# A change to a kernel

A Trainium2 kernel in raw Bass. Each change is traced through the code before it is run; then its result is given, and at the end why.

## The inputs

From the reference program:

~~~python
kernel_name = 'mk_prb_d1_jaxref_r4_513f70'
~~~

The reference program's inputs, by name, type and shape:

~~~text
L0_attn_x: float32 [1, 2048, 512]
L0_attn_slope_rate: float32 [16, 1, 1]
L0_attn_W_qkvu: float32 [2048, 512]
L0_attn_W_out: float32 [512, 512]
L0_ffn_w_router: float32 [512]
L0_ffn_wq: float32 [512, 2048]
L0_ffn_bq: float32 [2048]
L0_ffn_wk: float32 [512, 1024]
L0_ffn_bk: float32 [1024]
L0_ffn_wv: float32 [512, 1024]
L0_ffn_bv: float32 [1024]
L0_ffn_wo: float32 [2048, 512]
L0_ffn_w_gate: float32 [512, 2048]
L0_ffn_w_up: float32 [512, 2048]
L0_ffn_w_down: float32 [2048, 512]
L0_ffn_ln1_w: float32 [512]
L0_ffn_ln2_w: float32 [512]
~~~

## The kernel

This version passes the check below. Parts that the changes do not touch are left out, as marked.

~~~python
import concourse.bass as bass
from concourse import mybir
from contextlib import ExitStack
P = 128
N_TOK, DM = 2048, 512
NH, DH = 16, 32
NK = DM // P
GROUP = 256
G = N_TOK // GROUP
CH = GROUP // P
N_TILES = N_TOK // P
SEL = N_TOK // 8
NS = SEL // P
FH, FKV, FD = 16, 8, 128
FF = 2048
NPROJ = 8
PER_SLOT = NPROJ // CH
XT_AHEAD = 4
LN_AHEAD = 5
NX = 3
NBASE = 6
def build(nc, x, WT, WoT, s_hid, s_row, s_head, w_router, wq, bq, wk, bk, wv, bv, wo, w_gate, w_up,
# ... lines 23 to 25 left out
    V, S, T, Q = nc.vector, nc.scalar, nc.tensor, nc.gpsimd
# ... lines 27 to 32 left out
    with ctx:
        def sb(name, shape, dt=f32, c=ctx):
            return c.enter_context(nc.sbuf_tensor(name, shape, dt))
        ident = sb("ident", [P, P])
        tri = sb("tri", [P, P], bf16)
        below = sb("below", [P, P], bf16)
        above = sb("above", [P, P], bf16)
        ones_sq = sb("ones_sq", [P, P], bf16)
# ... lines 41 to 51 left out
        score_all, n_ge, n_gt, n_eq, rank, chosen, place, before = (col(N_TILES) for _ in range(8))
        stats = sb("stats", [P, NX, 6])
        mv = sb("mv", [P, NX, 2])
        chosen_b = sb("chosen_b", [P, N_TILES], bf16)
        tok2 = sb("tok2", [P, N_TILES, 2], bf16)
# ... lines 57 to 62 stand in the diff
        Woh, Wol = (sb(n, [P, NK, DM], f32r, ca) for n in ("Woh", "Wol"))
        xTh, xTl = (sb(n, [P, 2, NK, GROUP], f32r, ca) for n in ("xTh", "xTl"))
        KT, QT, UT = (sb(n, [P, 2, NK, GROUP], f32, ca) for n in ("KT", "QT", "UT"))
        VT = sb("VT", [P, 2, CH, DM], f32, ca)
        BASE = sb("BASE", [P, NBASE, DM], f32, ca)
        kh, kl, qh, ql = (sb(n, [P, NK, P], f32r, ca) for n in ("kh", "kl", "qh", "ql"))
        qdec, uo, sq = (sb(n, [P, NK, P], f32, ca) for n in ("qdec", "uo", "sq"))
        uoh, uol = (sb(n, [P, NK, P], f32r, ca) for n in ("uoh", "uol"))
        kdec = sb("kdec", [P, DM], f32, ca)
# ... lines 72 to 76 left out
        state, state_dec, kv_new = (sb(n, [P, NK, P], f32, ca) for n in ("state", "state_dec", "kv_new"))
        BM = sb("BM", [P, P], f32, ca)
# ... lines 79 to 85 left out
        one_hot = s_bc.bitcast(bf16).rearrange("p (n s) -> p n s", n=N_TILES)
        lag = R[:, 0, 0:P]
        ahead = R[:, 0, P:2 * P]
        cb = ExitStack()
# ... lines 90 to 93 left out
        tab = sb("tab", [P, NS * 2 * FD], f32, cb)
        CS = sb("CS", [P, 2, SEL], f32, cb)
        bvb = sb("bvb", [P, FKV * FD], f32, cb)
        bqk = sb("bqk", [P, FKV + FH], f32, cb)
        ln12 = sb("ln12", [P, 2, NK], f32, cb)
        causal = sb("causal", [P, 3 * P], f32, cb)
# ... lines 100 to 106 stand in the diff
        rope1, rope2 = (sb(n, [P, 2, SEL], f32, cb) for n in ("rope1", "rope2"))
        staged = sb("staged", [P, 2, 2 * SEL], f32, cb)
        SM, PR = (sb(n, [P, 3 * P], f32, cb) for n in ("SM", "PR"))
        PN = sb("PN", [P, 2, 3 * P], f32, cb)
# ... lines 111 to 117 stand in the diff
        sel_score, gate, sumsq, sd_s, r_s = (fsmall[:, 16 + 2 * n:18 + 2 * n] for n in range(5))
        scrap = staged[:, 0, :]
        def wide(w):
            return lambda i: w.rearrange("(k p) n -> p k n", p=P)[:, :, i * DM:(i + 1) * DM]
        def tall(w):
# ... lines 123 to 143 stand in the diff
        def sems(names):
            return [ctx.enter_context(nc.semaphore(n)) for n in names.split()]
        class Chain:
            def __init__(self, eng, done):
                self.eng, self.done, self.n = eng, done, 0
            def link(self, ins):
                self.n += 1
                ins.then_inc(self.done, 1)
                self.eng.wait_ge(self.done, self.n)
        x_in = sems("x_in_0 x_in_1 x_in_2")
        const_in, sbc_in, score_out = sems("const_in sbc_in score_out")
        w_raw = sems("w_raw_k w_raw_q w_raw_v w_raw_u w_raw_o")
        stored = sems("stored_even stored_odd")
        raw_in = sems("raw_in_even raw_in_odd")
        part_in, picked, scattered = sems("part_in picked scattered")
        consts, slopes_ok, iota_ok, masks_ok, tok_ok, lag_ok = sems("consts slopes_ok iota_ok masks_ok tok_ok lag_ok")
        decays_ok, dec_ok, bm_ok, causal_ok = sems("decays_ok dec_ok bm_ok causal_ok")
        w_hi, w_lo, w_lo_pool = sems("w_hi w_lo w_lo_pool")
# ... lines 162 to 175 stand in the diff
        g_ps, u_ps, sg_ok, mt_ok, mt_hi, mt_lo = sems("g_ps u_ps sg_ok mt_ok mt_hi mt_lo")
        down_ps, delta_ok = sems("down_ps delta_ok")
        def last_use(b):
            if b < 0:
                return unit_ps, 0
            k, i = order[b][0], int(order[b][1])
# ... lines 182 to 191 left out
        def _(sp):
# ... lines 193 to 201 left out
            def store(N):
                sp.wait_ge(final_ok, N + 1)
                sp.dma_start(out_t[N], R[:, N % 2, :]).then_inc(stored[N % 2], 16)
# ... lines 205 to 210 left out
            for N in slots_of_chunks:
# ... lines 212 to 214 left out
                if M < N_TILES:
                    if M + 2 < N_TILES and M + 2 > NX + 1:
                        load_x(M + 2)
                    if M % 4 == 3:
                        sp.wait_ge(score_ok, M + 1)
# ... lines 220 to 225 left out
                if N == N_TILES - CH:
                    sp.wait_ge(proj_ps, NPROJ * G)
# ... lines 228 to 231 left out
                    sp.dma_start(ln12[:, 0, :], ln1).then_inc(part_in, 16)
                    sp.dma_start(ln12[:, 1, :], ln2).then_inc(part_in, 16)
# ... lines 234 to 243 left out
        def _(act):
# ... lines 245 to 262 left out
            def evacuate(tile):
# ... lines 264 to 266 left out
                if j == 0:
# ... lines 268 to 272 left out
                    if name == "V":
                        act.wait_ge(w_lo_pool, 1), act.wait_ge(pv_ps, used), act.wait_ge(kv_ps, used)
# ... lines 275 to 280 left out
                S.activation(dst, B[2 + tile % 2][:], ACT.Silu if name in "KQ" else ACT.Copy).then_inc(proj_sb, 1)
            def split_high(N):
                act.wait_ge(proj_sb, NPROJ * (N // CH) + 4)
                act.wait_ge(s_ps, 2 * N), act.wait_ge(k_lo, N), act.wait_ge(q_lo, N)
                cols = slice(N % CH * P, (N % CH + 1) * P)
                S.activation(kh[:], KT[:, N // CH % 2, :, cols], ACT.Copy).then_inc(k_hi, 1)
                S.activation(qh[:], QT[:, N // CH % 2, :, cols], ACT.Copy).then_inc(q_hi, 1)
            def rms_sd(N):
                act.wait_ge(rms_ps, N + 1)
                act.wait_ge(final_ok, N)
                S.activation(sd_o, B[7][:, 0:1], ACT.Sqrt, scale=1.0 / DM, bias=eps_rms).then_inc(sd_o_ok, 1)
            def decay_tables(part):
# ... lines 293 to 296 left out
                if part:
# ... lines 298 to 300 left out
                    S.activation(KD[:], KD[:], ACT.Exp, scale=age).then_inc(decays_ok, 1)
            def block_hi(b):
                act.wait_ge(raw_in[b % 2], 16 * (b // 2 + 1))
                act.wait_ge(*last_use(b - 3))
                S.activation(whi[b % 3][:], raw[b % 2][:], ACT.Copy).then_inc(fw_hi, 1)
# ... lines 306 to 310 left out
            for N in slots_of_chunks:
# ... lines 312 to 330 left out
                if N + XT_AHEAD < N_TILES:
                    xt_high(N + XT_AHEAD)
                if tiles and N != -1:
                    evacuate(tiles[2])
                if N == -2:
# ... lines 336 to 341 stand in the diff
                    S.activation(sq[:], tiles4(B[4][:]), ACT.Square).then_inc(sq_ok, 1)
                    act.wait_ge(out_ps, N), act.wait_ge(uo_lo, N)
                    S.activation(uoh[:], uo[:], ACT.Copy).then_inc(uo_hi, 1)
                if tiles:
# ... lines 346 to 367 stand in the diff
                    return
                act.wait_ge(unit_ps, u + 1)
                if u >= 2:
                    act.wait_ge(staged_ok, u - 1)
                for i in range(2):
                    head = 4 * int(k[1]) + 2 * p + i + (FKV if k[0] == "Q" else 0)
# ... lines 374 to 383 left out
            def unit_high(u):
                act.wait_ge(staged_ok, u + 1)
# ... lines 386 to 395 stand in the diff
                    unit_high(u - 1)
                if u % 2:
                    block_hi(u // 2 + 3)
            unit_high(before_heads - 1)
            S.activation(gate, sel_score, ACT.Exp, scale=-1.0).then_inc(gate_ok, 1)
            for h in range(STEPS):
# ... lines 402 to 407 left out
                if 1 <= h <= FH:
                    act.wait_ge(pt_ps, h)
                    if h >= 3:
                        act.wait_ge(ot_ps, h - 2)
                    S.activation(PTh[:, (h - 1) % 2, :], B[4][:, 0:3 * P], ACT.Copy).then_inc(pt_hi, 1)
                if 2 <= h <= FH + 1:
                    act.wait_ge(ot_ps, h - 1)
# ... lines 415 to 422 stand in the diff
                    block_hi(block_of[split_after[h]])
# ... lines 424 to 430 stand in the diff
                    act.wait_ge(g_ps, m + 1)
                    if m >= 2:
                        act.wait_ge(mt_ok, m - 1)
                    S.activation(sg[:, m % 2, :], B[m % 2][:], ACT.Silu).then_inc(sg_ok, 1)
                block_hi(block_of[f"G{j}"] + 3) if block_of[f"G{j}"] + 3 < len(order) else None
                for p in range(2):
                    m = 2 * j + p
                    act.wait_ge(mt_ok, m + 1)
                    S.activation(QRh[:, 2 * m:2 * m + 2, :].rearrange("p h m -> p (h m)"), staged[:, m % 2, :],
                                 ACT.Copy).then_inc(mt_hi, 1)
# ... lines 441 to 444 left out
        def _(dve):
            ch = Chain(dve, dve_chain)
# ... lines 447 to 455 left out
            def ln_norm(M):
# ... lines 457 to 461 left out
                V.tensor_scalar(XN[:, s, :], X[:, s, :], mv[:, s, 0:1], rstd[:, s:s + 1], ALU.subtract,
                                ALU.mult).then_inc(xn_ok, 1)
            def router(M):
                dve.wait_ge(const_in, 64), dve.wait_ge(xn_ok, M + 1)
                V.tensor_tensor_reduce(out=kv_new[:].rearrange("p k m -> p (k m)"), in0=XN[:, M % NX, :], in1=wr_b[:],
                                       scale=1.0, scalar=0.0, op0=ALU.mult, op1=ALU.add,
                                       accum_out=score_all[:, M:M + 1]).then_inc(score_ok, 1)
            def xt_low(M):
                at = slice(M % CH * P, (M % CH + 1) * P)
                dve.wait_ge(xt_hi, M + 1)
                V.tensor_tensor(xTl[:, M // CH % 2, :, at], tiles4(B[5][:]), xTh[:, M // CH % 2, :, at].bitcast(f32),
                                ALU.subtract).then_inc(xt_lo, 1)
            def weights_lo(n):
# ... lines 475 to 478 left out
                V.tensor_tensor(dst, src, hi.bitcast(f32), ALU.subtract).then_inc(w_lo, 1)
            def rank_tokens(first, last):
                if first == 0:
                    dve.wait_ge(sbc_in, 16), dve.wait_ge(score_ok, N_TILES)
# ... lines 483 to 498 left out
                V.tensor_scalar(chosen_b[:], rank, float(SEL), None, ALU.is_lt).then_inc(rank_ok, 1)
            def place_tokens():
                dve.wait_ge(cnt_ps, 1), dve.wait_ge(rank_ok, 1)
                ch.link(V.tensor_copy(n_gt, B[5][:, N_TILES:2 * N_TILES]))
                ch.link(V.tensor_tensor_scan(before, n_gt, n_ge, 0.0, ALU.add, ALU.bypass))
                ch.link(V.tensor_tensor(before, before, n_gt, ALU.subtract))
                ch.link(V.tensor_tensor(place, B[5][:, 0:N_TILES], before, ALU.add))
                ch.link(V.tensor_scalar(n_eq, chosen, -float(N_TOK), float(N_TOK), ALU.mult, ALU.add))
                ch.link(V.tensor_tensor(place, place, n_eq, ALU.add))
                for n in range(N_TILES):
                    ins = V.tensor_scalar(one_hot[:, n, :], slots[:], place[:, n:n + 1], None, ALU.is_equal)
                ins.then_inc(oh_ok, 1)
            def token_indices():
                dve.wait_ge(idx_ps, 1)
                ch.link(V.tensor_copy(idx_f[:], B[5][:, 0:2 * NS]))
                for t in range(NS):
                    ins = V.scalar_tensor_tensor(out=idx[:, t:t + 1], in0=idx_f[:, 2 * t + 1:2 * t + 2],
# ... lines 516 to 537 stand in the diff
                dve.wait_ge(stored[N % 2], 16 * (N // 2))
                dve.wait_ge(base_ok, N + 1)
                V.scalar_tensor_tensor(out=R[:, N % 2, :], in0=B[7][:], scalar=r_o, in1=BASE[:, N % NBASE, :],
                                       op0=ALU.mult, op1=ALU.add).then_inc(final_ok, 1)
# ... lines 542 to 551 left out
            V.tensor_scalar(nshid, shid, -1.0, None, ALU.mult).then_inc(slopes_ok, 1)
            dve.wait_ge(iota_ok, 3)
            V.tensor_scalar(lag, lag, 0.0, None, ALU.max).then_inc(lag_ok, 1)
            for M in range(NX):
                router(M)
                dve.wait_ge(score_ok, M + 1)
            ch.link(V.memset(BM[:], 0.0))
            for r in range(4):
                V.memset(BM[DH * r:DH * r + DH, DH * r:DH * r + DH], 1.0)
            V.memset(state[:], 0.0).then_inc(bm_ok, 1)
            dve.wait_ge(bm_ok, 1)
            for N in slots_of_chunks:
                M = N + LN_AHEAD
                if M < N_TILES:
# ... lines 566 to 577 stand in the diff
                    router(M)
                    if N < 0:
                        dve.wait_ge(score_ok, M + 1)
                if N >= 0:
# ... lines 582 to 590 stand in the diff
                    weights_lo(4)
                if N == -1:
# ... lines 593 to 607 stand in the diff
                    ins = V.tensor_tensor_reduce(out=hs[:, t, :], in0=src[:, t, :], in1=src[:, t, :], scale=1.0,
                                                 scalar=0.0, op0=ALU.mult, op1=ALU.add, accum_out=sumsq[:, t:t + 1])
                ins.then_inc(var_s_ok, 1)
                dve.wait_ge(sd_s_ok, n + 2)
                ch.link(V.reciprocal(r_s, sd_s))
# ... lines 613 to 618 stand in the diff
                ch.link(V.bn_stats(stats[:, t, :], xs[:, t, :]))
            for t in range(NS):
                ins = V.bn_aggr(mv[:, t, :], stats[:, t, :])
            ins.then_inc(var_s_ok, 1)
            dve.wait_ge(sd_s_ok, 1)
            ch.link(V.reciprocal(r_s, sd_s))
# ... lines 625 to 638 stand in the diff
                    dve.wait_ge(unit_hi, u - 1), dve.wait_ge(unit_lo, u - 1)
                if k[0] == "V":
                    dve.wait_ge(unit_ps, u + 1), dve.wait_ge(part_in, 16 * 5)
                    i = int(k[1])
                    V.tensor_tensor(staged[:, u % 2, :], B[u % 2][:], bvb[:, i * DM:(i + 1) * DM], ALU.add)\
                        .then_inc(staged_ok, 1)
                    return
                dve.wait_ge(unit_b, kq_count(u)), dve.wait_ge(cs_ok, 1)
# ... lines 647 to 654 left out
                V.tensor_tensor(staged[:, u % 2, :].rearrange("p (a m) -> p a m", a=2), rope1[:], rope2[:],
                                ALU.add).then_inc(staged_ok, 1)
# ... lines 657 to 673 left out
            for h in range(STEPS):
                if h < FH:
                    dve.wait_ge(sc_ps, h + 1), dve.wait_ge(exp_ok, h)
                    for t, cols in ((0, slice(0, P)), (1, slice(P, 3 * P))):
                        ins = V.tensor_tensor_reduce(out=SM[:, cols], in0=B[2 + h % 2][:, cols], in1=causal[:, cols],
                                                     scale=1.0, scalar=-3.0e38, op0=ALU.add, op1=ALU.max,
                                                     accum_out=top[:, h % 2, t:t + 1])
# ... lines 681 to 691 stand in the diff
                        dve.wait_ge(pt_ps, h - 1)
                    ch.link(V.reciprocal(pinv[:, h % 2, :], psum_[:, h % 2, :]))
# ... lines 694 to 706 stand in the diff
            ch.link(V.tensor_scalar(gate, gate, 1.0, None, ALU.add))
            ch.link(V.reciprocal(gate, gate))
            dve.wait_ge(wo_ps, FH)
            for t in range(NS):
                ins = V.tensor_copy(ao[:, t, :], B[6 + t][:])
            ch.link(ins)
            for t in range(NS):
# ... lines 714 to 721 stand in the diff
                    dve.wait_ge(sg_ok, m + 1), dve.wait_ge(u_ps, m + 1)
                    if m >= 2:
                        dve.wait_ge(mt_hi, m - 1), dve.wait_ge(mt_lo, m - 1)
                    V.tensor_tensor(staged[:, m % 2, :], sg[:, m % 2, :], B[2 + m % 2][:], ALU.mult)\
# ... lines 726 to 735 left out
            for t in range(NS):
                V.tensor_scalar(hs[:, t, :], ao[:, t, :], gate[:, t:t + 1], None, ALU.mult).then_inc(delta_ok, 1)
        @block.gpsimd
        def _(pool):
# ... lines 740 to 745 left out
            Q.memset(ident[:], 0.0).then_inc(pool_chain, 1)
            Q.memset(tri[:], 1.0).then_inc(pool_chain, 1)
            Q.memset(below[:], 1.0).then_inc(pool_chain, 1)
            Q.memset(above[:], 1.0).then_inc(pool_chain, 1)
# ... lines 750 to 762 left out
            Q.iota(tok2[:, :, 1], pattern=[[1, N_TILES]], base=0, channel_multiplier=0,
                   allow_small_or_imprecise_dtypes=True).then_inc(tok_ok, 1)
            def base(M):
                pool.wait_ge(xn_ok, M + 1)
                pool.wait_ge(final_ok, max(M - NBASE + 1, 0))
                Q.tensor_tensor(BASE[:, M % NBASE, :], X[:, M % NX, :], XN[:, M % NX, :], ALU.add)\
                    .then_inc(base_ok, 1)
            def weights_lo(n):
                pool.wait_ge(w_hi, n + 1)
                Q.tensor_tensor(Wl[:, :, n * DM:(n + 1) * DM], raw_qkvu[n], Wh[:, :, n * DM:(n + 1) * DM].bitcast(f32),
                                ALU.subtract).then_inc(w_lo_pool, 1)
            def q_low(N):
                pool.wait_ge(q_hi, N + 1)
                Q.tensor_tensor(ql[:], QT[:, N // CH % 2, :, N % CH * P:(N % CH + 1) * P], qh[:].bitcast(f32),
                                ALU.subtract).then_inc(q_lo, 1)
            def q_decayed(N):
                pool.wait_ge(inter_ps, N), pool.wait_ge(decays_ok, 1), pool.wait_ge(proj_sb, NPROJ * (N // CH) + 4)
                Q.tensor_tensor(qdec[:], QT[:, N // CH % 2, :, N % CH * P:(N % CH + 1) * P], QD[:], ALU.mult)\
                    .then_inc(q_dec, 1)
            def state_decayed(N):
# ... lines 783 to 788 stand in the diff
            def gather():
                pool.wait_ge(idx_ok, 1)
                for t in range(NS):
                    for dst, src in ((xs[:, t, :], x), (tab[:, t * 2 * FD:(t + 1) * 2 * FD], rope)):
                        Q.indirect_dma_start(out=dst, out_offset=None, in_=src,
                                             in_offset=bass.IndirectOffsetOnAxis(ap=idx[:, t:t + 1], axis=0))\
                            .then_inc(picked, 16)
            def block_lo(b):
                pool.wait_ge(fw_hi, b + 1)
                pool.wait_ge(*last_use(b - 3))
                Q.tensor_tensor(wlo[b % 3][:], raw[b % 2][:], whi[b % 3][:].bitcast(f32), ALU.subtract)\
                    .then_inc(fw_lo, 1)
            base(0)
            base(1)
            for N in slots_of_chunks:
                if N == -2:
                    weights_lo(2)
# ... lines 806 to 825 stand in the diff
                Q.affine_select(out=causal[:, blk * P:(blk + 1) * P], in_=causal[:, blk * P:(blk + 1) * P],
                                compare_op=ALU.is_ge, fill=-1.0e38, base=0, pattern=[[-1, P]], channel_multiplier=1)\
                    .then_inc(causal_ok, 1)
            for b in range(2, len(order)):
                block_lo(b)
            for t in range(NS):
                pool.wait_ge(delta_ok, t + 1)
                Q.indirect_dma_start(out=out, out_offset=bass.IndirectOffsetOnAxis(ap=idx[:, t:t + 1], axis=0),
                                     in_=hs[:, t, :], in_offset=None, compute_op=ALU.add).then_inc(scattered, 16)
            pool.wait_ge(scattered, 16 * NS)
        @block.tensor
        def _(pe):
# ... lines 838 to 842 left out
            def transposed(M):
                pe.wait_ge(xn_ok, M + 1), pe.wait_ge(masks_ok, 1)
                pe.wait_ge(xt_lo, M), pe.wait_ge(k_dec, max(M - XT_AHEAD + 1, 0))
# ... lines 846 to 850 left out
            def project(tile, beside=nothing):
# ... lines 852 to 854 left out
                if i == 0:
                    pe.wait_ge(xt_lo, CH * (g + 1))
# ... lines 857 to 861 left out
                if tile >= 2:
                    pe.wait_ge(proj_sb, tile - 1)
                bank = B[2 + tile % 2]
                steps = 3 * NK
                for step in range(steps):
# ... lines 867 to 871 left out
                    else:
                        for m in (2 * step, 2 * step + 1):
                            half, k, n = m // steps, m % steps // 3, m % 3
                            cols = slice(lo + (2 * j + half) * P, lo + (2 * j + half + 1) * P)
# ... lines 876 to 881 left out
            def score(N, half, step):
                if step == 0:
                    if half == 0:
                        pe.wait_ge(k_hi, N + 1), pe.wait_ge(q_hi, N + 1)
                        pe.wait_ge(k_lo, N + 1), pe.wait_ge(q_lo, N + 1)
                    pe.wait_ge(masked, 4 * N + 2 * half)
# ... lines 888 to 894 left out
                if step == 3 * NK - 1:
                    ins.then_inc(s_ps, 1)
            def rms(N, step):
                if step == 2:
                    pe.wait_ge(sq_ok, N + 1), pe.wait_ge(final_ok, N), pe.wait_ge(consts, 1)
# ... lines 900 to 915 left out
            def inside(N, step):
                if step == 2:
                    pe.wait_ge(masked, 4 * N + 4)
                if step % 3 == 2:
# ... lines 920 to 925 left out
                    if j == NK - 1:
                        ins.then_inc(pv_ps, 1)
            transposed(0)
            transposed(1)
            for N in slots_of_chunks:
# ... lines 931 to 938 left out
                buf = N // CH % 2
                if tiles:
                    project(tiles[0], lambda step: score_and_rms(N, step))
# ... lines 942 to 957 stand in the diff
                    for step in range(3 * NK):
# ... lines 959 to 988 stand in the diff
            def block_ready(b):
                pe.wait_ge(fw_hi, b + 1), pe.wait_ge(fw_lo, b + 1)
            def hidden_transposed(n):
                pe.wait_ge(hs_ok, n + 1)
                pe.wait_ge(masked, 4 * N_TILES)
                if n == 0:
                    pe.wait_ge(final_ok, N_TILES)
# ... lines 996 to 1000 left out
            def pair(bank, b, p):
                for i in range(2):
                    cols = slice((2 * p + i) * P, (2 * p + i + 1) * P)
# ... lines 1004 to 1007 left out
            def unit(u):
                k, p = units[u]
                b = block_of[k]
                block_ready(b)
                if u >= 2:
                    if units[u - 2][0][0] == "V":
                        pe.wait_ge(staged_ok, u - 1)
                    else:
                        pe.wait_ge(unit_b, kq_count(u - 2))
                if k[0] == "V":
                    for n in range(NK):
                        rows = slice(p * P, (p + 1) * P)
                        ins = split_matmuls(B[u % 2][:], (HTh[:, n, rows], HTl[:, n, rows]),
                                            (whi[b % 3][:, n, :], wlo[b % 3][:, n, :]), n == 0, n == NK - 1)
                else:
                    ins = pair(B[u % 2], b, p)
                ins.then_inc(unit_ps, 1)
            pe.wait_ge(picked, 16 * 2 * NS), pe.wait_ge(masked, 4 * N_TILES)
            for half in range(2):
                for t in range(NS):
                    at = half * SEL + t * P
                    ins = T.transpose(B[2][:, at:at + P], tab[:, t * 2 * FD + half * P:t * 2 * FD + (half + 1) * P],
# ... lines 1030 to 1036 stand in the diff
                if h < FH:
                    kv = h // (FH // FKV)
                    pe.wait_ge(unit_lo, kq_unit(h)), pe.wait_ge(cs_ok, 1)
                    if h >= 2:
                        pe.wait_ge(sm_ok, h - 1)
                    for rows, width, at in ((slice(0, P), P, 0), (slice(P, SEL), SEL, P)):
# ... lines 1043 to 1048 stand in the diff
                        ins = T.transpose(B[4][:, n * P:(n + 1) * P], PN[:, (h - 1) % 2, n * P:(n + 1) * P], ident[:])
                    ins.then_inc(pt_ps, 1)
                if 2 <= h <= FH + 1:
                    g = h - 2
                    kv = g // (FH // FKV)
                    cols = slice(kv * FD, (kv + 1) * FD)
                    pe.wait_ge(pt_lo, g + 1), pe.wait_ge(ot_lo, g)
                    split_matmuls(B[5][:, 0:SEL], (Vh[:, 0, cols], Vl[:, 0, cols]),
# ... lines 1057 to 1065 stand in the diff
                    if g % 4 == 0:
                        block_ready(b)
                    pe.wait_ge(ot_lo, g + 1)
                    for t in range(NS):
                        rows = slice(t * P, (t + 1) * P)
                        ins = split_matmuls(B[6 + t][:], (OTh[:, g % 2, rows], OTl[:, g % 2, rows]),
# ... lines 1072 to 1078 stand in the diff
                    block_ready(b)
                    for p in range(2):
                        m = 2 * j + p
# ... lines 1082 to 1132 left out
~~~

## The check

Each version is built for the chip and then run in the instruction-level simulator with its race detector on. The run must end, and the outputs must be finite and agree with the reference within bounds. A version can fail by a data race, a semaphore race, a deadlock, NaN or inf, wrong values, a read of memory that it has not written, or a refusal by the build. The simulator fills memory that was never written with NaN and refuses most reads of bytes that still belong to an earlier tile.

## Change 1, to the kernel above

~~~diff
--- before.py
+++ after.py
@@ -57,6 +57,7 @@
         idx_f = sb("idx_f", [P, 2 * NS])
         idx = sb("idx", [P, NS], i32)
         wr_b = sb("wr_b", [P, DM])
+        fsmall = sb("fsmall", [P, 48])
         slots = sb("slots", [P, SEL], bf16)
         ca = ExitStack()
         Wh, Wl = (sb(n, [P, NK, 4 * DM], f32r, ca) for n in ("Wh", "Wl"))
@@ -100,7 +101,6 @@
         QRl = sb("QRl", [P, FH, SEL], f32r, cb)
         KRh, KRl = (sb(n, [P, FKV, SEL], f32r, cb) for n in ("KRh", "KRl"))
         Vh, Vl = (sb(n, [P, NS, FKV * FD], f32r, cb) for n in ("Vh", "Vl"))
-        HT = sb("HT", [P, NK, SEL], f32, cb)
         HTh, HTl = (sb(n, [P, NK, SEL], f32r, cb) for n in ("HTh", "HTl"))
         ao = sb("ao", [P, NS, DM], f32, cb)
         qb = sb("qb", [P, 2, 2, SEL], f32, cb)
@@ -111,7 +111,6 @@
         PTh, PTl = (sb(n, [P, 2, 3 * P], f32r, cb) for n in ("PTh", "PTl"))
         OTh, OTl = (sb(n, [P, 2, SEL], f32r, cb) for n in ("OTh", "OTl"))
         sg = sb("sg", [P, 2, 2 * SEL], f32, cb)
-        fsmall = sb("fsmall", [P, 48], f32, cb)
         cb.close()
         hs, xsn, xs = XX[:, 0:NS, :], XX[:, NS:2 * NS, :], XX[:, 2 * NS:, :]
         top, ntop, psum_, pinv = (fsmall[:, 4 * n:4 * n + 4].rearrange("p (a b) -> p a b", a=2) for n in range(4))
@@ -123,21 +122,24 @@
             return lambda i: w.rearrange("(h p) n -> p h n", p=P)[:, 4 * i:4 * i + 4, :]
         source = {"K": wide(wk), "V": wide(wv), "Q": wide(wq), "O": tall(wo), "G": wide(w_gate), "U": wide(w_up),
                   "D": tall(w_down)}
-        order = ["K0", "K1", "V0", "V1", "Q0", "Q1", "O0", "Q2", "O1", "Q3", "O2", "O3",
+        order = ["K0", "K1", "Q0", "V0", "V1", "Q1", "O0", "Q2", "O1", "Q3", "O2", "O3",
                  "G0", "U0", "G1", "U1", "D0", "G2", "U2", "D1", "G3", "U3", "D2", "D3"]
         block_of = {k: n for n, k in enumerate(order)}
-        units = [(k, p) for k in ("K0", "K1", "V0", "V1", "Q0", "Q1", "Q2", "Q3") for p in range(2)]
-        before_heads = 10
+        units = [(k, p) for k in ("K0", "K1", "Q0", "V0", "V1", "Q1", "Q2", "Q3") for p in range(2)]
+        before_heads = 6
         STEPS = FH + 3
-        def unit_of_step(h):
-            return before_heads + h // 2 if h % 2 == 0 and before_heads + h // 2 < len(units) else None
+        def units_of_step(h):
+            if h < 2:
+                return [before_heads + 2 * h, before_heads + 2 * h + 1]
+            u = before_heads + 3 + h // 2
+            return [u] if h % 2 == 0 and u < len(units) else []
         def kq_unit(h):
-            return 9 + h // 2 if h >= 4 else before_heads
+            return before_heads + 3 + h // 2 if h >= 4 else before_heads
         def kq_count(u):
             return sum(units[n][0][0] != "V" for n in range(u + 1))
         rank_in = {(N_TILES - 4, 0): (0, 3), (N_TILES - 4, 1): (3, 6), (N_TILES - 3, 0): (6, 9),
                    (N_TILES - 3, 1): (9, 12), (N_TILES - 2, 0): (12, 14), (N_TILES - 2, 1): (14, N_TILES)}
-        split_after = {2: "O1", 6: "Q3", 7: "O2", 11: "O3", 12: "G0", 15: "U0"}
+        split_after = {0: "O0", 2: "Q2", 5: "O1", 7: "Q3", 9: "O2", 11: "O3", 13: "G0", 15: "U0"}
         B = [ctx.enter_context(nc.psum_tensor(f"bank{i}", [P, 512], f32)) for i in range(8)]
         def tiles4(ap):
             return ap.rearrange("p (k m) -> p k m", k=4)
@@ -162,14 +164,14 @@
         var_ok, sd_ln_ok, xn_ok, score_ok, base_ok = sems("var_ok sd_ln_ok xn_ok score_ok base_ok")
         xt_ps, xt_hi, xt_lo, proj_ps, proj_sb = sems("xt_ps xt_hi xt_lo proj_ps proj_sb")
         k_hi, q_hi, k_lo, q_lo, q_dec, kt_ps, k_dec = sems("k_hi q_hi k_lo q_lo q_dec kt_ps k_dec")
-        s_ps, masked, inter_ps, kv_ps, pv_ps = sems("s_ps masked inter_ps kv_ps pv_ps")
+        s_ps, masked, inter_ps, kv_ps, kv_masked, pv_ps = sems("s_ps masked inter_ps kv_ps kv_masked pv_ps")
         state_dk, state_ok, uo_ok, sq_ok, uo_hi, uo_lo = sems("state_dk state_ok uo_ok sq_ok uo_hi uo_lo")
         rms_ps, sd_o_ok, out_ps, final_ok = sems("rms_ps sd_o_ok out_ps final_ok")
         rank_ok, cnt_ps, oh_ok, idx_ps, idx_ok = sems("rank_ok cnt_ps oh_ok idx_ps idx_ok")
         dve_chain, pool_chain = sems("dve_chain pool_chain")
         fw_hi, fw_lo = sems("fw_hi fw_lo")
         var_s_ok, sd_s_ok, hs_ok, ht_ps, tab_ps = sems("var_s_ok sd_s_ok hs_ok ht_ps tab_ps")
-        cs_ok, ht_ok, ht_hi, ht_lo = sems("cs_ok ht_ok ht_hi ht_lo")
+        cs_ok, ht_hi, ht_lo = sems("cs_ok ht_hi ht_lo")
         unit_ps, unit_b, staged_ok, unit_hi, unit_lo = sems("unit_ps unit_b staged_ok unit_hi unit_lo")
         sc_ps, sm_ok, exp_ok, pn_ok, pt_ps, pt_hi, pt_lo = sems("sc_ps sm_ok exp_ok pn_ok pt_ps pt_hi pt_lo")
         ot_ps, ot_hi, ot_lo, wo_ps, gate_ok = sems("ot_ps ot_hi ot_lo wo_ps gate_ok")
@@ -336,6 +338,8 @@
                     weights_hi(4)
                 if N == -1:
                     decay_tables(0)
+                if N >= N_TILES - CH:
+                    block_hi(N - (N_TILES - CH))
                 if N >= 0:
                     act.wait_ge(uo_ok, N + 1)
                     act.wait_ge(rms_ps, N)
@@ -346,22 +350,17 @@
                     evacuate(tiles[3])
                 if N == -1:
                     decay_tables(1)
-                if N == N_TILES - 2:
-                    block_hi(0)
-                    block_hi(1)
-            rms_sd(N_TILES - 1)
             def norm_sd(n, func_input, scale, bias):
                 S.activation(sd_s, func_input, ACT.Sqrt, scale=scale, bias=bias).then_inc(sd_s_ok, 1)
-            def scaled_transpose(n):
+            def hidden_high(n):
                 act.wait_ge(ht_ps, n + 1), act.wait_ge(part_in, 16 * 5)
-                for k in range(NK):
-                    ins = S.activation(HT[:, k, :], B[k // 2][:, (k % 2) * SEL:(k % 2 + 1) * SEL], ACT.Copy,
-                                       scale=ln12[:, n, k:k + 1])
-                ins.then_inc(ht_ok, 1)
-                act.wait_ge(ht_ok, n + 1)
                 if n:
                     act.wait_ge(unit_ps, len(units))
-                S.activation(HTh[:], HT[:], ACT.Copy).then_inc(ht_hi, 1)
+                else:
+                    act.wait_ge(final_ok, N_TILES)
+                for k in range(NK):
+                    S.activation(HTh[:, k, :], B[k // 2][:, (k % 2) * SEL:(k % 2 + 1) * SEL], ACT.Copy,
+                                 scale=ln12[:, n, k:k + 1]).then_inc(ht_hi, 1)
             def unit_bias(u):
                 k, p = units[u]
                 if k[0] == "V":
@@ -386,10 +385,11 @@
                 S.activation(unit_dst(u, 0), staged[:, u % 2, :], ACT.Copy).then_inc(unit_hi, 1)
             act.wait_ge(var_s_ok, 1)
             norm_sd(0, mv[:, 0:NS, 1], 1.0, eps_ln)
+            rms_sd(N_TILES - 1)
             act.wait_ge(var_s_ok, 2)
             norm_sd(1, sumsq, 1.0 / DM, eps_rms)
+            hidden_high(0)
             block_hi(2)
-            scaled_transpose(0)
             for u in range(before_heads):
                 unit_bias(u)
                 if u:
@@ -415,8 +415,7 @@
                     if h >= 4:
                         act.wait_ge(wo_ps, h - 3)
                     S.activation(OTh[:, (h - 2) % 2, :], B[5][:, 0:SEL], ACT.Copy).then_inc(ot_hi, 1)
-                u = unit_of_step(h)
-                if u is not None:
+                for u in units_of_step(h):
                     unit_bias(u)
                     unit_high(u)
                 if h in split_after:
@@ -424,7 +423,7 @@
             block_hi(14)
             act.wait_ge(var_s_ok, 3)
             norm_sd(2, sumsq, 1.0 / DM, eps_rms)
-            scaled_transpose(1)
+            hidden_high(1)
             for j in range(4):
                 for p in range(2):
                     m = 2 * j + p
@@ -516,22 +515,17 @@
                                                  scalar=float(P), in1=idx_f[:, 2 * t:2 * t + 1], op0=ALU.mult,
                                                  op1=ALU.add)
                 ins.then_inc(idx_ok, 1)
-            def k_low(N):
-                dve.wait_ge(k_hi, N + 1)
-                V.tensor_tensor(kl[:], KT[:, N // CH % 2, :, N % CH * P:(N % CH + 1) * P], kh[:].bitcast(f32),
-                                ALU.subtract).then_inc(k_lo, 1)
             def mask(N, half):
                 dve.wait_ge(s_ps, 2 * N + half + 1), dve.wait_ge(pv_ps, N), dve.wait_ge(dec_ok, 1)
                 for b in range(2):
                     r = 2 * half + b
                     V.tensor_tensor(A[:].rearrange("p (j r) m -> p r j m", r=4)[:, r], tiles4(B[b][:]),
                                     DEC[:].rearrange("p (j r) m -> p r j m", r=4)[:, r], ALU.mult).then_inc(masked, 1)
-            def new_state(N):
-                dve.wait_ge(kv_ps, N + 1), dve.wait_ge(state_dk, N + 1), dve.wait_ge(bm_ok, 1)
-                dve.wait_ge(score_ok, min(N + LN_AHEAD + 1, N_TILES))
-                ch.link(V.tensor_tensor(kv_new[:], tiles4(B[6][:]), BM[:].unsqueeze(1).to_broadcast([P, NK, P]),
-                                        ALU.mult))
-                V.tensor_tensor(state[:], kv_new[:], state_dec[:], ALU.add).then_inc(state_ok, 1)
+            def state_part(N):
+                dve.wait_ge(kv_ps, N + 1), dve.wait_ge(bm_ok, 1)
+                dve.wait_ge(score_ok, min(N + LN_AHEAD + 1, N_TILES)), dve.wait_ge(state_ok, N)
+                V.tensor_tensor(kv_new[:], tiles4(B[6][:]), BM[:].unsqueeze(1).to_broadcast([P, NK, P]), ALU.mult)\
+                    .then_inc(kv_masked, 1)
             def final(N):
                 dve.wait_ge(out_ps, N + 1), dve.wait_ge(sd_o_ok, N + 1)
                 ch.link(V.reciprocal(r_o, sd_o))
@@ -566,12 +560,17 @@
                     ln_stats(M)
                 if (N, 0) in rank_in:
                     rank_tokens(*rank_in[N, 0])
+                if N == N_TILES - 1:
+                    place_tokens()
                 if N >= 0:
                     mask(N, 0)
+                if 0 <= N < N_TILES - 1:
                     dve.wait_ge(kt_ps, N + 1), dve.wait_ge(kv_ps, N)
                     V.tensor_tensor(kdec[:], B[5][:], KD[:], ALU.mult).then_inc(k_dec, 1)
                 if (N, 1) in rank_in:
                     rank_tokens(*rank_in[N, 1])
+                if N == N_TILES - 1:
+                    token_indices()
                 if M < N_TILES:
                     ln_norm(M)
                     dve.wait_ge(state_ok, max(N, 0))
@@ -582,9 +581,8 @@
                     mask(N, 1)
                     if N >= 1:
                         final(N - 1)
-                    new_state(N)
-                if -1 <= N < N_TILES - 1:
-                    k_low(N + 1)
+                    if N < N_TILES - 1:
+                        state_part(N)
                 if N + XT_AHEAD < N_TILES:
                     xt_low(N + XT_AHEAD)
                 if N == -2:
@@ -593,15 +591,10 @@
                     dve.wait_ge(decays_ok, 1), dve.wait_ge(masks_ok, 3)
                     V.tensor_tensor(DEC[:], DEC[:], tri[:].unsqueeze(1).to_broadcast([P, NH, P]), ALU.mult)\
                         .then_inc(dec_ok, 1)
-                if N == N_TILES - 1:
-                    place_tokens()
                 if N >= 0:
                     at = slice(N % CH * P, (N % CH + 1) * P)
                     dve.wait_ge(pv_ps, N + 1), dve.wait_ge(uo_hi, N), dve.wait_ge(uo_lo, N)
                     V.tensor_tensor(uo[:], tiles4(B[4][:]), UT[:, N // CH % 2, :, at], ALU.mult).then_inc(uo_ok, 1)
-            token_indices()
-            final(N_TILES - 1)
-            dve.wait_ge(final_ok, N_TILES), dve.wait_ge(stored[0], 8 * N_TILES), dve.wait_ge(stored[1], 8 * N_TILES)
             dve.wait_ge(picked, 16 * 2 * NS)
             def normed(n, src):
                 for t in range(NS):
@@ -613,6 +606,12 @@
                 for t in range(NS):
                     ins = V.tensor_scalar(hs[:, t, :], src[:, t, :], r_s[:, t:t + 1], None, ALU.mult)
                 ins.then_inc(hs_ok, 1)
+            def hidden_low(n):
+                for k in range(NK):
+                    dve.wait_ge(ht_hi, NK * n + k + 1)
+                    V.scalar_tensor_tensor(out=HTl[:, k, :], in0=B[k // 2][:, (k % 2) * SEL:(k % 2 + 1) * SEL],
+                                           scalar=ln12[:, n, k:k + 1], in1=HTh[:, k, :].bitcast(f32), op0=ALU.mult,
+                                           op1=ALU.subtract).then_inc(ht_lo, 1)
             def low_of(dst, src, high, done):
                 V.tensor_tensor(dst, src, high.bitcast(f32), ALU.subtract).then_inc(done, 1)
             for t in range(NS):
@@ -625,14 +624,15 @@
             for t in range(NS):
                 ch.link(V.tensor_scalar(xsn[:, t, :], xs[:, t, :], mv[:, t, 0:1], r_s[:, t:t + 1], ALU.subtract,
                                         ALU.mult))
+            normed(0, xsn)
+            final(N_TILES - 1)
             for t in range(NS):
-                ch.link(V.tensor_tensor_reduce(out=hs[:, t, :], in0=xsn[:, t, :], in1=wr_b[:], scale=1.0, scalar=0.0,
+                ch.link(V.tensor_tensor_reduce(out=ao[:, t, :], in0=xsn[:, t, :], in1=wr_b[:], scale=1.0, scalar=0.0,
                                                op0=ALU.mult, op1=ALU.add, accum_out=sel_score[:, t:t + 1]))
-            normed(0, xsn)
             dve.wait_ge(tab_ps, 1)
             V.tensor_copy(CS[:].rearrange("p a m -> p (a m)"), B[2][:]).then_inc(cs_ok, 1)
-            dve.wait_ge(ht_hi, 1)
-            low_of(HTl[:], HT[:], HTh[:], ht_lo)
+            dve.wait_ge(final_ok, N_TILES), dve.wait_ge(stored[0], 8 * N_TILES), dve.wait_ge(stored[1], 8 * N_TILES)
+            hidden_low(0)
             def stage(u):
                 k, p = units[u]
                 if u >= 2:
@@ -681,11 +681,6 @@
                     ch.link(ins)
                     V.tensor_scalar(ntop[:, h % 2, :], top[:, h % 2, :], -(float(FD) ** -0.5), None, ALU.mult)\
                         .then_inc(sm_ok, 1)
-                if 1 <= h <= FH:
-                    dve.wait_ge(pt_hi, h)
-                    if h >= 3:
-                        dve.wait_ge(ot_ps, h - 2)
-                    low_of(PTl[:, (h - 1) % 2, :], B[4][:, 0:3 * P], PTh[:, (h - 1) % 2, :], pt_lo)
                 if h < FH:
                     dve.wait_ge(exp_ok, h + 1)
                     if h >= 2:
@@ -694,13 +689,17 @@
                     for t, cols in ((0, slice(0, P)), (1, slice(P, 3 * P))):
                         ins = V.tensor_scalar(PN[:, h % 2, cols], PR[:, cols], pinv[:, h % 2, t:t + 1], None, ALU.mult)
                     ins.then_inc(pn_ok, 1)
+                if 1 <= h <= FH:
+                    dve.wait_ge(pt_hi, h)
+                    if h >= 3:
+                        dve.wait_ge(ot_ps, h - 2)
+                    low_of(PTl[:, (h - 1) % 2, :], B[4][:, 0:3 * P], PTh[:, (h - 1) % 2, :], pt_lo)
                 if 2 <= h <= FH + 1:
                     dve.wait_ge(ot_hi, h - 1)
                     if h >= 4:
                         dve.wait_ge(wo_ps, h - 3)
                     low_of(OTl[:, (h - 2) % 2, :], B[5][:, 0:SEL], OTh[:, (h - 2) % 2, :], ot_lo)
-                u = unit_of_step(h)
-                if u is not None:
+                for u in units_of_step(h):
                     stage(u)
                     unit_low(u)
             dve.wait_ge(gate_ok, 1)
@@ -714,8 +713,7 @@
                 ins = V.tensor_tensor(xs[:, t, :], xsn[:, t, :], ao[:, t, :], ALU.add)
             ch.link(ins)
             normed(1, xs)
-            dve.wait_ge(ht_hi, 2)
-            low_of(HTl[:], HT[:], HTh[:], ht_lo)
+            hidden_low(1)
             for j in range(4):
                 for p in range(2):
                     m = 2 * j + p
@@ -783,6 +781,13 @@
                 pool.wait_ge(state_ok, N), pool.wait_ge(bm_ok, 1)
                 Q.tensor_tensor(state_dec[:], state[:], bdec.unsqueeze(2).to_broadcast([P, NK, P]), ALU.mult)\
                     .then_inc(state_dk, 1)
+            def new_state(N):
+                pool.wait_ge(kv_masked, N + 1), pool.wait_ge(state_dk, N + 1)
+                Q.tensor_tensor(state[:], kv_new[:], state_dec[:], ALU.add).then_inc(state_ok, 1)
+            def k_low(N):
+                pool.wait_ge(k_hi, N + 1)
+                Q.tensor_tensor(kl[:], KT[:, N // CH % 2, :, N % CH * P:(N % CH + 1) * P], kh[:].bitcast(f32),
+                                ALU.subtract).then_inc(k_lo, 1)
             def uo_low(N):
                 pool.wait_ge(uo_hi, N + 1), pool.wait_ge(out_ps, N)
                 Q.tensor_tensor(uol[:], uo[:], uoh[:].bitcast(f32), ALU.subtract).then_inc(uo_lo, 1)
@@ -806,20 +811,25 @@
                     weights_lo(3)
                 if N >= 1:
                     uo_low(N - 1)
+                if N >= 0 and N < N_TILES - 1:
+                    q_decayed(N + 1)
                 if -1 <= N < N_TILES - 1:
-                    if N == -1:
-                        q_low(N + 1)
-                    q_decayed(N + 1)
-                    if N >= 0:
-                        q_low(N + 1)
-                    state_decayed(N + 1)
+                    q_low(N + 1)
+                    k_low(N + 1)
+                if N == -1:
+                    q_decayed(0)
                 if N + XT_AHEAD < N_TILES:
                     base(N + XT_AHEAD)
+                if N >= 0 and N < N_TILES - 1:
+                    new_state(N)
+                if -1 <= N < N_TILES - 1:
+                    state_decayed(N + 1)
                 if N == N_TILES - 2:
                     block_lo(0)
-                    block_lo(1)
+                if N == N_TILES - 1:
+                    gather()
             uo_low(N_TILES - 1)
-            gather()
+            block_lo(1)
             Q.memset(causal[:], 0.0).then_inc(causal_ok, 1)
             pool.wait_ge(causal_ok, 1)
             for blk in (0, 2):
@@ -942,16 +952,25 @@
                 else:
                     for step in range(3 * NK):
                         score_and_rms(N, step)
-                pe.wait_ge(xt_lo, min(N + XT_AHEAD, N_TILES))
-                for k in range(NK):
-                    ins = T.transpose(B[5][:, k * P:(k + 1) * P], KT[:, buf, k, N % CH * P:(N % CH + 1) * P], ident[:])
-                ins.then_inc(kt_ps, 1)
+                if N < N_TILES - 1:
+                    pe.wait_ge(xt_lo, min(N + XT_AHEAD, N_TILES))
+                    for k in range(NK):
+                        ins = T.transpose(B[5][:, k * P:(k + 1) * P], KT[:, buf, k, N % CH * P:(N % CH + 1) * P],
+                                          ident[:])
+                    ins.then_inc(kt_ps, 1)
                 pe.wait_ge(q_dec, N + 1), pe.wait_ge(state_ok, N), pe.wait_ge(bm_ok, 1)
                 pe.wait_ge(uo_ok, N), pe.wait_ge(sq_ok, N)
                 for j in range(NK):
                     ins = T.matmul(B[4][:, j * P:(j + 1) * P], state[:, j, :], qdec[:, j, :], start=j == 0,
                                    stop=False, skip_group_check=True)
                 ins.then_inc(inter_ps, 1)
+                if N == N_TILES - 1:
+                    pe.wait_ge(oh_ok, 1)
+                    for t in range(NS):
+                        for n in range(N_TILES):
+                            ins = T.matmul(B[5][:, 2 * t:2 * t + 2], one_hot[:, n, t * P:(t + 1) * P], tok2[:, n, :],
+                                           start=n == 0, stop=n == N_TILES - 1)
+                    ins.then_inc(idx_ps, 1)
                 if tiles:
                     project(tiles[1], lambda step: score(N, 1, step))
                 else:
@@ -959,30 +978,26 @@
                         score(N, 1, step)
                 if N >= 1:
                     project_out(N - 1)
-                pe.wait_ge(k_dec, N + 1), pe.wait_ge(proj_sb, NPROJ * (N // CH) + 6)
-                for j in range(NK):
-                    cols = slice(j * P, (j + 1) * P)
-                    ins = T.matmul(B[6][:, cols], kdec[:, cols], VT[:, buf, N % CH, cols], start=True, stop=True)
-                ins.then_inc(kv_ps, 1)
+                pe.wait_ge(proj_sb, NPROJ * (N // CH) + 6)
+                if N < N_TILES - 1:
+                    pe.wait_ge(k_dec, N + 1), pe.wait_ge(kv_masked, N)
+                    for j in range(NK):
+                        cols = slice(j * P, (j + 1) * P)
+                        ins = T.matmul(B[6][:, cols], kdec[:, cols], VT[:, buf, N % CH, cols], start=True, stop=True)
+                    ins.then_inc(kv_ps, 1)
                 if N + XT_AHEAD < N_TILES:
                     transposed(N + XT_AHEAD)
-                if N == N_TILES - 1:
-                    pe.wait_ge(rank_ok, 1), pe.wait_ge(tok_ok, 1)
-                    T.matmul(B[5][:, 0:N_TILES], above[:], chosen_b[:], start=True, stop=True)
-                    T.matmul(B[5][:, N_TILES:2 * N_TILES], ones_sq[:], chosen_b[:], start=True, stop=True)\
-                        .then_inc(cnt_ps, 1)
                 if tiles:
                     project(tiles[2], lambda step: inside(N, step))
                     project(tiles[3])
                 else:
                     for step in range(3 * NK):
                         inside(N, step)
-            pe.wait_ge(oh_ok, 1)
-            for t in range(NS):
-                for n in range(N_TILES):
-                    ins = T.matmul(B[5][:, 2 * t:2 * t + 2], one_hot[:, n, t * P:(t + 1) * P], tok2[:, n, :],
-                                   start=n == 0, stop=n == N_TILES - 1)
-            ins.then_inc(idx_ps, 1)
+                if N == N_TILES - 2:
+                    pe.wait_ge(rank_ok, 1), pe.wait_ge(tok_ok, 1), pe.wait_ge(k_dec, N + 1)
+                    T.matmul(B[5][:, 0:N_TILES], above[:], chosen_b[:], start=True, stop=True)
+                    T.matmul(B[5][:, N_TILES:2 * N_TILES], ones_sq[:], chosen_b[:], start=True, stop=True)\
+                        .then_inc(cnt_ps, 1)
             for step in range(3 * NK):
                 score_and_rms(N_TILES, step)
             project_out(N_TILES - 1)
@@ -1030,7 +1045,7 @@
                                       ident[:])
             ins.then_inc(tab_ps, 1)
             hidden_transposed(0)
-            pe.wait_ge(ht_hi, 1), pe.wait_ge(ht_lo, 1)
+            pe.wait_ge(ht_hi, NK), pe.wait_ge(ht_lo, NK)
             for u in range(before_heads):
                 unit(u)
             for h in range(STEPS):
@@ -1043,6 +1058,10 @@
                         ins = split_matmuls(B[2 + h % 2][:, at:at + width], (QRh[:, h, rows], QRl[:, h, rows]),
                                             (KRh[:, kv, 0:width], KRl[:, kv, 0:width]), True, True)
                     ins.then_inc(sc_ps, 1)
+                for u in units_of_step(h):
+                    unit(u)
+                if h == 2:
+                    pe.wait_ge(unit_lo, before_heads + 4)
                 if 1 <= h <= FH:
                     pe.wait_ge(pn_ok, h), pe.wait_ge(pt_lo, h - 1)
                     for n in range(3):
@@ -1057,9 +1076,6 @@
                                   (PTh[:, g % 2, 0:SEL], PTl[:, g % 2, 0:SEL]), True, False)
                     split_matmuls(B[5][:, P:SEL], (Vh[:, 1, cols], Vl[:, 1, cols]),
                                   (PTh[:, g % 2, SEL:], PTl[:, g % 2, SEL:]), False, True).then_inc(ot_ps, 1)
-                u = unit_of_step(h)
-                if u is not None:
-                    unit(u)
                 if h >= 3:
                     g = h - 3
                     b = block_of[f"O{g // 4}"]
@@ -1072,7 +1088,7 @@
                                             (whi[b % 3][:, g % 4, :], wlo[b % 3][:, g % 4, :]), g == 0, g == FH - 1)
                     ins.then_inc(wo_ps, 1)
             hidden_transposed(1)
-            pe.wait_ge(ht_hi, 2), pe.wait_ge(ht_lo, 2)
+            pe.wait_ge(ht_hi, 2 * NK), pe.wait_ge(ht_lo, 2 * NK)
             def gate_up(j):
                 for k, done, first in (("G", g_ps, 0), ("U", u_ps, 2)):
                     b = block_of[f"{k}{j}"]
~~~

### Trace

1. Hunks in order.
- `fsmall` [P,48] moves from scope `cb` to `ctx`; `HT` and `ht_ok` go; semaphore `kv_masked` is new.
- `order` and `units` put Q0 before V0, V1; `before_heads` 10→6; `units_of_step`, `kq_unit`, `split_after` are rewritten.
- ACT: `block_hi(0)`, `block_hi(1)` at N=14, 15; `rms_sd(15)` moves behind `norm_sd(0)`; `hidden_high` writes `HTh` from B[0], B[1], four `ht_hi` increments; `block_hi(2)` follows it.
- DVE: `k_low` and the state add leave; `state_part` writes `kv_new` from B[6]; `place_tokens` moves up within N=15 and `token_indices` enters it; `final(15)` follows `normed(0, xsn)`; the score reduce writes `ao`; `hidden_low` writes `HTl`; the `PTl` block moves down.
- Pool: `new_state`, `k_low` arrive; `gather()` at N=15; `block_lo(1)` after `uo_low(15)`.
- PE: K transpose (B[5]) and kv matmul (B[6]) skipped at N=15; index matmuls (B[5]) at N=15; count matmuls at the end of N=14; units move ahead of the P transpose; new `unit_lo` wait at h=2.

2. `kv_new` and `state`. `router` also writes `kv_new`. Can `router(M)` of trip N overwrite it while Pool's `new_state(N-1)` reads? `dve.wait_ge(state_ok, max(N, 0))` precedes it, and `new_state(N-1)` raises `state_ok` to N. `state_part(N)` waits `score_ok` N+6 and `state_ok` N. B[6] rewrite: `pe.wait_ge(kv_masked, N)`. `state` is written after `kv_masked` N+1, hence `kv_ps` N+1; that matmul follows the `state`-reading matmul of trip N, and the Trainium skill ("TensorE: Matmul & The Clock Gate") has matmuls complete in program order. `state_dec` rewrite waits `state_ok`. `state_ok` ends at 15; PE at N=15 needs 15.

3. Pool order, trip N=5: `q_decayed(6)` waits `inter_ps` 6 (PE trip 5, which needs `q_dec` 6 and `state_ok` 5 from Pool trip 4). `k_low(6)` waits `k_hi` 7, whose writer waits `s_ps` 12, both halves of score(5), so `kl` is free. `new_state(5)` needs `kv_masked` 6; PE's kv matmul needs `k_dec` 6 from DVE, nothing from Pool trip 5. No cycle. `kl` (f32r) joins `ql`, `uol` as an SBUF output of `Q.tensor_tensor`; no PSUM operand.

4. B[5] at the end. Count matmuls wait `k_dec` 15, the read of B[5] in trip 14, and `rank_ok`, raised in DVE trip 14 by `rank_in[14,1]`. `place_tokens` (trip 15) waits `cnt_ps`; its B[5] reads are linked before `oh_ok`. Index matmuls wait `oh_ok`; `tok_ok` was waited earlier on PE. PE reaches them after score(15,0) and the inter matmul, neither needing DVE trip 15: `masked` 60, `uo_ok` 15 come from trip 14. `token_indices` waits `idx_ps`, then `mask(15,1)`; PE issues score(15,1) after. `one_hot` overlays `s_bc`, whose readers lie in the omitted body of `rank_tokens`; `place_tokens` waits `rank_ok` 1.

5. New cycle through `final(15)`? Pool: `gather()` then `uo_low(15)`. ACT: `var_s_ok` 1 → `norm_sd(0)` → `rms_sd(15)` (waits `rms_ps` 16, `final_ok` 15) → `var_s_ok` 2 → `norm_sd(1)`. DVE: `picked` → `bn_aggr` → `sd_s_ok` 1 → `var_s_ok` 2 → `sd_s_ok` 2 → `final(15)`. `rms_ps` 16 needs `sq_ok` 16 only, and `final(14)` is in trip 15. `out_ps` 16 needs `uo_low(15)`, behind a non-blocking `gather`. Every wait has a producer upstream.

6. `fsmall`. `r_s`, `sd_s`, `sumsq` are now written before `final_ok` 16; `ctx` gives them bytes outside the `ca`/`cb` overlay. `xs`, `xsn`, `hs` live in `XX`, whose allocation is left out.

7. Overlay of `cb` on `ca`. `cb` is opened after the `ca` tensors, and the passing code fenced its DVE writes with `dve.wait_ge(final_ok, N_TILES), dve.wait_ge(stored[0], 8 * N_TILES), ...`. That fence now stands after `out=ao[:, t, :]` and after `V.tensor_copy(CS[:]..., B[2][:])`. What lies beneath? Per partition `ca` begins: `Wh`, `Wl` 32 KiB each (0–64), `Woh`, `Wol` 8 each (64–80), `xTh`, `xTl` (80–96), `KT`, `QT`, `UT` (96–120), `VT` (120–128), `BASE` 12 KiB (128–140), then 2 KiB tiles. In `cb`, lines 90–93 are left out; `raw`, `whi`, `wlo` at [P,4,512] f32 are 2+3+3 blocks of 8 KiB = 64 KiB by their use, loaded once `proj_ps` is complete. Among the printed ones: `tab` 2, `CS` 2, `bvb` 4, `causal` 1.5, `QRl` 16, `KRh/KRl` 16, `Vh/Vl` 16, `HTh/HTl` 8, `ao` 4. `QRh` (16 KiB) and exact offsets are unprinted, so the overlap cannot be fixed.

8. `ao` write. It follows `final(15)` with no wait between. `final(15)` waited `out_ps` 16, `sd_o_ok` 16, `base_ok` 16, so all PE, Pool and ACT work on `ca` tensors is complete. Outstanding: `final(15)` itself, reading `BASE[:, 3]` and writing `R[:, 1]`, and the stores from `R`. Removing `HT` shifts `ao` 4 KiB down: printed sizes ahead of it sum to about 66 KiB, plus 64 gives 130, plus `QRh` 146. At 146–150 KiB it covers the 2 KiB tiles (`qh`…`qdec`), already idle. `R` is allocated near the end of `ca`, past `state` and `BM`, beyond 166 KiB by the printed sizes. The printed lines show no collision. The output is scrap; `ao` is rewritten by `tensor_copy` before its read.

9. `CS` write. The reduces are `ch.link`ed, and `tab_ps` follows every projection on PE, so `xTh`, near its offset, is done. The fence still precedes `hidden_low(0)` and every `stage`.

10. `HTh`. `hidden_high(0)` waits `final_ok` 16, and `ht_ps` 1. ACT and DVE now both read B[0], B[1]. k=0 and k=1 share B[0]. `hidden_low` k=0 waits only `ht_hi` 1, then reads `B[0][:, 0:256]`, while ACT goes directly to k=1, reading `B[0][:, 256:512]`. Nothing orders those two; likewise k=2 on DVE with k=3 on ACT in B[1]. The Trainium skill ("PSUM — Partial Sum Buffer") states that two engines on one bank × quadrant collide, ScalarE-read with VectorE-read included, even at disjoint columns. For n=0 DVE waits `stored` first, which delays it, but `stored` chains from `final_ok`, not from `ht_hi` 2. For n=1 DVE sits on `ht_hi` 5 after `normed(1, xs)`, and starts just as ACT begins k=1. The removed `low_of(HTl, HT, HTh)` read SBUF only, so this pairing is new.

11. Heads. Units 6–9 (V0, V1) run at h=0,1; unit 10 at h=2 (6+3+1), unit 15 at h=12. `kq_unit(4)`=11 needs unit 10 low; `kq_unit(14)`=16. `unit_lo` 10 at h=2 covers `Vh`, `Vl`. `block_hi` sequence: 3,4,5 (u=1,3,5), 6..13 by `split_after`, 14: in order. `block_hi(5)` waits last use of block 2, units 4, 5, already run. `block_hi(7)` at h=2 waits block 4, done at h=1; PE needs it at h=6. `block_hi(8)` at h=5 waits unit 11 (h=4). `block_hi(9)` at h=7 waits O0, last g=3 at h=6, needed h=10. `last_use` is partly left out. `PTl` after `PN`: PE's transpose at h needs `pt_lo` h−1 from DVE step h−1, still upstream.

12. Weighing. Counts and waits close in steps 2–5 and 11; the overlay accesses of steps 8–9 show no printed collision. Step 10 leaves ACT and DVE reads of one PSUM bank unordered on every schedule, first at `hidden_low(0)`, overlapping most plainly at n=1. The forecast is a PSUM bank conflict reported as a data race; a pass remains if the detector lets two readers of disjoint columns through.

Verdict before the run: it fails with a data race (chance of passing: 35 in 100).

### Result

The version failed with a data race.

~~~text
PsumBankConflict: PSUM bank conflict (core 0): DVE READ(bank0) and the earlier Activation READ(bank0) both use PSUM bank 0, partitions 0-31, and nothing orders them: the earlier instruction is Activation instruction #211 and engine DVE is only synchronized with Activation instructions through #210.
Prior Instruction I-830 : ACT Activation out=[dt.float32r@HTh_set+256:[[1024, 128], [1, 256]]] in=[dt.float32@bank0_set+256:[[512, 128], [1, 256]], 0, dt.float32@ln12_set+1:[[8, 128], [1, 1]], 0] func=ActivationFunctionType.Copy  update:S[ht_hi]++1
Current Instruction I-2102 : DVE TensorScalarPtr wait:S[ht_hi]>=1 out=[dt.float32r@HTl_set:[[1024, 128], [1, 256]]] in=[dt.float32@bank0_set:[[512, 128], [1, 256]], dt.float32@ln12_set:[[8, 128], [1, 1]], dt.float32@HTh_set:[[1024, 128], [1, 256]]] op0=AluOpType.mult reverse0=False op1=AluOpType.subtract reverse1=False apply_transpose=False is_tensor_scalar_addr=False is_scalar_tensor_tensor=True is_tensor_tensor_scan=False negate_second_output=False  update:S[ht_lo]++1
~~~

## Trying a fix

Step 10 found this. The message is its n=0, k=0 case: I-2102 is `hidden_low` behind `ht_hi` 1, #210; I-830, Activation #211, is `hidden_high` at k=1, whose source `bank0_set+256` is still bank 0. DVE must await both reads of each bank.

~~~diff
--- before.py
+++ after.py
@@ -609,5 +609,5 @@
             def hidden_low(n):
                 for k in range(NK):
-                    dve.wait_ge(ht_hi, NK * n + k + 1)
+                    dve.wait_ge(ht_hi, NK * n + k // 2 * 2 + 2)
                     V.scalar_tensor_tensor(out=HTl[:, k, :], in0=B[k // 2][:, (k % 2) * SEL:(k % 2 + 1) * SEL],
                                            scalar=ln12[:, n, k:k + 1], in1=HTh[:, k, :].bitcast(f32), op0=ALU.mult,
~~~

DVE now waits for counts 2, 2, 4, 4 at n=0 and 6, 6, 8, 8 at n=1, so both ACT reads of a bank precede its DVE reads. ACT makes four increments per call without waiting for `ht_lo`, so no cycle or unreachable count appears. Banks 0 and 1 stay separate, and both values of n are covered. The remaining risk is a later race in the reordered heads or in the overlay, whose offsets are not all printed. A pass is more likely than not. Chance of passing: 77 in 100.

The patched version passed the check.

The run confirms the wait of two increments per bank: DVE enters bank 0 or 1 only after both ACT reads there, at n=0 and n=1. It was not run on a chip. This cures the fault and keeps ACT on bank 1 free to overlap DVE on bank 0. It gives up only the overlap within one bank, which was the fault. The overlay whose offsets are unprinted was not flagged, which does not establish its layout.

## Why change 1 failed

The rule that decides the case comes from the Trainium skill, "PSUM — Partial Sum Buffer": two engines on one bank and quadrant collide, read against read and at disjoint columns included. Before the change, `low_of(HTl[:], HT[:], HTh[:], ht_lo)` read SBUF only, so ACT alone read the transposed tile from PSUM.

A chip would be harmed whenever the reads overlap (not run): the page reports `PSUM_COLLISION` and mostly wrong read data.

The trace in hindsight. Step 10 decided it. The result settles step 12's doubt: the detector does not pass two readers at disjoint columns.

Step 5 is false in "`rms_ps` 16 needs `sq_ok` 16 only": `rms(15)` also waits `final_ok` 15 and `consts` 1. It is also false in "non-blocking `gather`": `gather` opens with `pool.wait_ge(idx_ok, 1)`, though `token_indices` raises that earlier in DVE trip 15, so no cycle follows. Step 3 is false in "nothing from Pool trip 5": PE runs `project_out(4)` ahead of that kv matmul in trip 5, and `project_out(4)` consumes the output of `uo_low(4)`, which Pool runs in trip 5. The waits of `project_out` are left out, but step 5 itself ties `out_ps` to `uo_low`. `uo_low(4)` stands ahead of `new_state(5)` on Pool, so no cycle follows. Step 8 is unsupported in "past `state` and `BM`": the allocation of `R` is in left-out lines, so its place is unknown. Steps 4, 5, 6, 7, 8, 9 and 11 rested on left-out lines. The patched version keeps those accesses unchanged and the check did not flag them.

To carry over. When a change lets two engines access PSUM piece by piece, reading or writing, map each piece to its bank (`B[k // 2]` here) and quadrants. Check that every pair of accesses by different engines to one bank and quadrant is ordered, in either direction, and not only the pair that shares a piece. Here, where ACT reads first, the wait on DVE must cover ACT's last read of that bank.
